# A change to a kernel

A Trainium2 kernel in Tile. Each change is traced through the code before it is run; then its result is given, and at the end why.

## The kernel

This version passes the check below. Parts that the changes do not touch are left out, as marked.

~~~python
from contextlib import ExitStack
import concourse.bass as bass
import concourse.tile as tile
from concourse import mybir
from concourse.bass import ds
from concourse.masks import make_identity
from concourse._compat import with_exitstack
F32 = mybir.dt.float32
I32 = mybir.dt.int32
BF16 = mybir.dt.bfloat16
AF = mybir.ActivationFunctionType
ALU = mybir.AluOpType
AX = mybir.AxisListType
PSUM = bass.MemoryType.PSUM
DRAM = bass.MemoryType.DRAM
P = 128
NEG = -3.0e38
NEGT = -1.0e30
class InOrder:
    def __init__(self, tc, engine):
        self.tc, self.engine = tc, engine
    def __getattr__(self, name):
        call = getattr(self.engine, name)
        def pinned(*args, **kwargs):
            made = call(*args, **kwargs)
            self.tc.keep_in_program_order(made)
            return made
        return pinned
def fast_gnn(tc, ctx, sh, io, y_d):
    nc = tc.nc
    x, src, dst = io["x"], io["src"], io["dst"]
    ident, ones_row, ones_col = sh["ident"], sh["ones_row"], sh["ones_col"]
    TN, NT = sh["TN"], len(sh["rows"])
    N, D = x.shape
    KC = D // P
# ... lines 36 to 38 left out
    BN, NB, BR = TN, NT, TN + 1
    C = NB * BR
    R = 2
    NR = NB * R
    K0 = 7
    LINES = 6
    TB = 3
    CAPS = (34, 15, 12, 11, 9, 8, 7, 5, 4, 2)
    W = 64
    NBIN = 40
    G = 4
    FRW = max(w for w in range(64, 200) if NE % w == 0)
    NF = NE // FRW
    dram = ctx.enter_context(tc.tile_pool(name="fdram", bufs=1, space=DRAM))
    keep = ctx.enter_context(tc.tile_pool(name="fkeep", bufs=1))
    dve, act, pe, pool, sp = (InOrder(tc, e) for e in (nc.vector, nc.scalar, nc.tensor, nc.gpsimd, nc.sync))
# ... lines 55 to 60 left out
    acc = keep.tile([P, NT, D], F32, name="acc")
    ohs = keep.tile([P, NT, NR * TN], BF16, name="ohs")
    yT = ohs.rearrange("p t n -> p (t n)")[:, :2 * KC * N].bitcast(F32).rearrange("p (c n) -> p c n", c=KC)
    flag_i = keep.tile([1, 1], I32, name="flag_i")
    gctx = ctx.enter_context(ExitStack())
    gw = gctx.enter_context(tc.tile_pool(name="gw", bufs=1))
    gk = gctx.enter_context(tc.tile_pool(name="gwork", bufs=2))
    hp = gctx.enter_context(tc.tile_pool(name="hist", bufs=4))
    small = gctx.enter_context(tc.tile_pool(name="small", bufs=3))
    ps_t = gctx.enter_context(tc.tile_pool(name="ps_t", bufs=2, space=PSUM))
    ps_m = gctx.enter_context(tc.tile_pool(name="ps_m", bufs=2, space=PSUM))
    ps_q = gctx.enter_context(tc.tile_pool(name="ps_q", bufs=2, space=PSUM))
# ... lines 73 to 77 left out
    scratch = hp.tile([P, G * D], F32, name="hb")
# ... lines 79 to 91 left out
    taken = [0]
# ... lines 93 to 97 left out
        part = lent[:, taken[0]:taken[0] + size]
# ... lines 99 to 101 left out
    pool.iota(node, pattern=[[TN, NT]], base=0, channel_multiplier=1,
              allow_small_or_imprecise_dtypes=True)
# ... lines 104 to 110 left out
    pool.iota(iota_w, pattern=[[1, W]], base=0, channel_multiplier=0,
              allow_small_or_imprecise_dtypes=True)
    bins = iota_w[:, :NBIN]
    iota_p = gw.tile([P, 1], F32, name="iota_p")
    pool.iota(iota_p, pattern=[[0, 1]], base=0, channel_multiplier=1,
              allow_small_or_imprecise_dtypes=True)
    top_c = gw.tile([P, NB, R], F32, name="top_c")
    pool.iota(top_c, pattern=[[-BR, NB], [0, R]], base=C, channel_multiplier=0,
              allow_small_or_imprecise_dtypes=True)
    none_c = gw.tile([P, NB, R], F32, name="none_c")
    pool.iota(none_c, pattern=[[-BR, NB], [0, R]], base=C - BN, channel_multiplier=0,
              allow_small_or_imprecise_dtypes=True)
    after = borrowed(TN)
    pool.memset(after, 1.0)
    pool.affine_select(out=after, in_=after, compare_op=ALU.is_equal, fill=0.0, base=-1,
                       pattern=[[-1, TN]], channel_multiplier=1)
# ... lines 127 to 136 left out
    pool.affine_select(out=lower_b, in_=lower_b, compare_op=ALU.is_gt, fill=0.0, base=0,
                       pattern=[[1, TN]], channel_multiplier=-1)
# ... lines 139 to 142 left out
    negrow = gk.tile([P, D], F32, name="line", bufs=LINES)[0:1, :]
    pool.memset(negrow, NEGT)
    zerorow = gk.tile([P, D], F32, name="line", bufs=LINES)[0:1, :]
    pool.memset(zerorow, 0.0)
    xh = gw.tile([P, NT, 3, D], BF16, name="xh")
    negh = gk.tile([P, D], F32, name="line", bufs=LINES)[0:1, :].bitcast(BF16)
# ... lines 149 to 151 left out
    for k in range(3):
        part = negh[:, :D] if k == 0 else negh[:, D:]
# ... lines 154 to 159 left out
    weights = [[None] * 3, [None] * 3]
# ... lines 161 to 169 left out
        weights[layer][2] = wrel
# ... lines 171 to 176 left out
    pfr = ps_m.tile([P, D], F32, name="pm")
# ... lines 178 to 190 left out
    found = hp.tile([P, G * D], F32, name="hb").bitcast(I32)[:, :NT * FRW].rearrange(
        "p (t j) -> p t j", j=FRW)
# ... lines 193 to 207 left out
    shift = gw.tile([P, NT], F32, name="shift")
    def moments(t):
        st = small.tile([P, 6], F32, name="st")
# ... lines 211 to 230 left out
    def turned(rows, dest):
        pt = ps_t.tile([P, KC, P], F32, name="pt")
# ... lines 233 to 240 left out
    def root_part(layer, t):
        wr, br, _ = weights[layer]
        hT = gk.tile([P, KC, TN], F32, name="turn", bufs=3)
# ... lines 244 to 246 left out
        pm = ps_m.tile([P, D], F32, name="pm")
# ... lines 248 to 252 left out
        rt = gk.tile([P, D], F32, name="line", bufs=LINES)
        act.copy(rt[:TN], pm[:TN])
        sp.dma_start(root_d[layer][t * TN:(t + 1) * TN, :], rt[:TN])
    cnt = gw.tile([P, NT], F32, name="cnt")
# ... lines 257 to 285 left out
    pnx = ps_m.tile([P, D], F32, name="pm")
# ... lines 287 to 296 left out
    rest = borrowed(NT, W)
    left = gw.tile([P, NT], F32, name="left")
    def listed(t0, t1):
# ... lines 300 to 304 left out
        cand = hp.tile([P, G * D], F32, name="hb")[:, :NB * TB * W].rearrange(
# ... lines 306 to 320 left out
        for k in range(n):
            t = t0 + k
            pt = ps_t.tile([P, KC, P], F32, name="pt")
# ... lines 324 to 329 left out
        for t, _ in lts:
# ... lines 331 to 353 left out
    def gathers(rows):
        hb = hp.tile([P, G * D], F32, name="hb").rearrange("p (g d) -> p g d", g=G)
        for k, (table, *idx) in enumerate(rows):
            table, idx = (table, idx[0]) if len(idx) == 1 else (table_d[table], late_i[idx[0]][:, idx[1]:idx[1] + 1])
# ... lines 358 to 361 left out
    def wide():
        return gk.tile([P, 2, D], F32, name="wide", bufs=2)
    def merged(hb_g, aw, fresh):
        hb, g = hb_g
# ... lines 366 to 397 left out
        early.append([gathers(rows) for rows in grouped(own(0, t))])
# ... lines 399 to 417 left out
    ptot = ps_m.tile([P, D], F32, name="pm")
    pe.matmul(ptot[:TN, :NBIN], ones_b[:TN, :], cum[:TN, NT, :], start=True, stop=True)
    pos = ps_m.tile([P, D], F32, name="pm")
# ... lines 421 to 430 left out
    at = borrowed(NT, NBIN)
# ... lines 432 to 434 left out
    slot = gw.tile([P, NT], F32, name="slot")
# ... lines 436 to 442 left out
        for other in puts:
# ... lines 444 to 474 left out
    def block_steps(with_own):
        for t in range(NT):
            for b in range(NB):
                pq = ps_q.tile([P, R, D], F32, name="pq")
                for r in range(R):
                    oh = ohs[:BR, t, (b * R + r) * TN:(b * R + r + 1) * TN]
# ... lines 481 to 499 left out
    def first_phase(layer, lead, groups, lists, blocks, done):
        roots = in_turn([root_part(layer, t) for t in range(NT)])
        n_steps, given = NT * NB, 0
        def step():
            nonlocal done, given
# ... lines 505 to 508 left out
            next(blocks)
            done += 1
            while given < done * ROOT_PIECES * NT // n_steps:
                next(roots, None)
                given += 1
            next(blocks)
        while done < lead:
            step()
        for n, (rows, i, fresh, whole) in enumerate(groups):
# ... lines 518 to 522 left out
            if 2 * n > len(groups) and weights[layer][2] is None:
                load_rel(layer)
            hb_g = gathers(rows)
            while done < due:
                step()
            if fresh:
                aw = wide()
            if len(rows) < 4 and fresh:
                dve.tensor_max(aw[:TN, 0, :], hb_g[0][:TN, 0, :], hb_g[0][:TN, 1, :])
                assert len(rows) == 2
# ... lines 533 to 537 left out
        while done < n_steps:
            step()
        for _ in roots:
            pass
    def joined(aw, t):
        folded(aw, aw[:TN, 0, :])
        dve.tensor_max(acc[:TN, t, :], acc[:TN, t, :], aw[:TN, 0, :])
    def own_groups(layer, tiles):
        groups = []
        for t in tiles:
            parts_ = grouped(own(layer, t))
            for k, rows in enumerate(parts_):
                whole = (lambda aw, both, t=t: joined(aw, t)) if k + 1 == len(parts_) else None
                groups.append((rows, None, k == 0, whole))
        return groups
    def late_groups(layer):
        groups = []
        def kept(aw, both, i):
            ao = aw[:, 0, :]
            if both:
                ao = gk.tile([P, D], F32, name="line", bufs=LINES)
                folded(aw, ao[:TN])
            stored(late_d[i * TN:(i + 1) * TN, :], ao)
        for i in range(NT):
            parts_ = [[(layer, i, k) for k in range(CAPS[i])][j:j + G] for j in range(0, CAPS[i], G)]
            for k, rows in enumerate(parts_):
                whole = (lambda aw, both, i=i: kept(aw, both, i)) if k + 1 == len(parts_) else None
                groups.append((rows, i, k == 0, whole))
# ... lines 566 to 571 left out
    def conv(layer, t, agT):
        pm = ps_m.tile([P, D], F32, name="pm")
        for c in range(KC):
            pe.matmul(pm[:TN], agT[:, c, :], weights[layer][2][:, c, :], start=(c == 0), stop=False)
        pe.matmul(pm[:TN], ident[:TN, :TN], ahead.pop(t)[:TN], start=False, stop=True)
        return pm
    def hidden(t, pm):
        row = gk.tile([P, D], F32, name="line", bufs=LINES)
        act.activation(row[:TN], pm[:TN], AF.Relu)
        stored(table_d[1][t * BR:t * BR + BN, :], row)
        fetch_root(0, t + 3)
        yield from parts(t, row[:TN], dve)
    def residual(t, pm):
        xt = gk.tile([P, D], F32, name="line", bufs=LINES)
        sp.dma_start(xt[:TN], x[t * TN:(t + 1) * TN, :])
        fetch_root(1, t + 3)
        yield
        dve.scalar_tensor_tensor(acc[:TN, t, :], pm[:TN], 0.0, xt[:TN], op0=ALU.max, op1=ALU.add)
        moments(t)
        spread(t, t + 1)
        yield
        inverted(t, t + 1)
        yn = gk.tile([P, D], F32, name="line", bufs=LINES)
        normed(t, yn[:TN])
        stored(y_d[t * TN:(t + 1) * TN, :], yn)
# ... lines 597 to 602 stand in the diff
            for g in list(going):
                if next(g, True):
                    going.remove(g)
        def own_rest(t):
            aw = wide()
            for k, rows in enumerate(grouped(own(layer, t))):
                merged(gathers(rows), aw, k == 0)
            joined(aw, t)
        def backs(tiles):
            hb, _ = gathers([(late_d, slot_i[:, t:t + 1]) for t in tiles])
            for k, t in enumerate(tiles):
                dve.tensor_max(acc[:TN, t, :], acc[:TN, t, :], hb[:TN, k, :])
        def turn(t):
            turns[t] = gk.tile([P, KC, TN], F32, name="turn", bufs=3)
            turned(acc[:TN, t, :], turns[t])
        def ended(*tiles):
            for t in tiles:
# ... lines 620 to 623 left out
                g = finish(t, conv(layer, t, turns.pop(t)))
                next(g)
                on()
                going.append(g)
# ... lines 628 to 642 left out
        beside()
# ... lines 644 to 646 left out
        while going:
            on()
    pbad = ps_m.tile([P, D], F32, name="pm")
    pe.matmul(pbad[:1, :1], bads, ones_col, start=True, stop=True)
    dve.tensor_scalar(flag_i, pbad[:1, :1], 1.0, None, op0=ALU.min)
    first_phase(0, 6, late_groups(0) + own_groups(0, range(KEPT, EARLY)), set(),
                block_steps(set(range(KEPT))), 0)
    load_root(1)
    ready_steps = 5
    blocks = block_steps(set())
    def begun():
        for _ in range(2 * ready_steps):
            next(blocks)
    second_phase(0, hidden, begun)
# ... lines 661 to 669 stand in the diff
    ident, ones_row, ones_col = sh["ident"], sh["ones_row"], sh["ones_col"]
    TN, rows = sh["TN"], sh["rows"]
    NT = len(rows)
    N, D = x.shape
    KC = D // P
    NP = NT * P
    LE = src.shape[1]
    NE = P * LE
    EPS = 1e-5
    G = 4
    keep = ctx.enter_context(tc.tile_pool(name="keep", bufs=1))
    dram = ctx.enter_context(tc.tile_pool(name="dram", bufs=1, space=DRAM))
    xs = keep.tile([P, NT, D], F32, name="xs")
    yT = keep.tile([P, KC, N], F32, name="yT")
    gctx = ctx.enter_context(ExitStack())
    keep = gctx.enter_context(tc.tile_pool(name="wkeep", bufs=1))
    lane0 = keep.tile([P, 1], F32, name="lane0")
    nc.gpsimd.iota(lane0, pattern=[[0, 1]], base=0, channel_multiplier=LE,
                   allow_small_or_imprecise_dtypes=True)
    node = keep.tile([P, NT], F32, name="gnode")
    nc.gpsimd.iota(node, pattern=[[P, NT]], base=0, channel_multiplier=1,
                   allow_small_or_imprecise_dtypes=True)
    end_i = keep.tile([P, NT], I32, name="end_i")
    has = keep.tile([P, NT], F32, name="has")
    src_i = keep.tile([P, LE], I32, name="src_i")
    negm = keep.tile([P, LE], F32, name="negm")
    head_i = keep.tile([P, 1], I32, name="head_i")
    m_full = keep.tile([P, KC, P], F32, name="m_full")
    m_cont = keep.tile([P, KC, P], F32, name="m_cont")
    src_d = dram.tile([NE, 1], I32, name="src_d")
    dst_d = dram.tile([NE, 1], I32, name="dst_d")
    src_l = src_d.rearrange("(p j) o -> p (j o)", j=LE)
    dst_l = dst_d.rearrange("(p j) o -> p (j o)", j=LE)
    xn_d = dram.tile([N, D], F32, name="xn_d")
    h1_d = dram.tile([N, D], F32, name="h1_d")
    hist_d = [dram.tile([P, LE, D], F32, name=f"hist{i}_d") for i in range(2)]
    for t in range(NT):
        r = rows[t]
        nc.scalar.dma_start(xs[:r, t, :], x[t * P:t * P + r, :])
    nc.sync.dma_start(src_l, src)
    nc.sync.dma_start(dst_l, dst)
    with tc.tile_pool(name="srt", bufs=1) as sp, tc.tile_pool(name="srt2", bufs=2) as sp2, \
            tc.tile_pool(name="srt_ps", bufs=1, space=PSUM) as pp:
        d_i = sp.tile([P, LE], I32, name="d_i")
        nc.sync.dma_start(d_i, dst)
        pl_i = sp.tile([P, 1], I32, name="pl_i")
# ... lines 716 to 723 left out
        nc.vector.scalar_tensor_tensor(junk[:, 1:], df[:, 1:], 0.0, df[:, :LE - 1],
                                       op0=ALU.add, op1=ALU.is_lt, accum_out=bad[:, 0:1])
        nc.vector.tensor_tensor(bad[:, 1:2], df[:, 0:1], plf, op=ALU.is_lt)
# ... lines 727 to 730 left out
        trips = sp.tile([1, 1], I32, name="trips")
        nc.vector.tensor_scalar(trips, pbad, 1.0, float(LE), op0=ALU.min, op1=ALU.mult)
        n_trips = nc.values_load(trips[0:1, 0:1], min_val=0, max_val=LE)
        ids = sp.tile([P, NP], F32, name="ids")
        nc.gpsimd.iota(ids, pattern=[[1, NP]], base=0, channel_multiplier=0,
                       allow_small_or_imprecise_dtypes=True)
# ... lines 737 to 740 left out
        nc.gpsimd.affine_select(out=lower, in_=lower, compare_op=ALU.is_gt, fill=0.0, base=0,
                                pattern=[[1, P]], channel_multiplier=-1)
        count = sp.tile([P, NP], F32, name="count")
        nc.vector.memset(count, 0.0)
        place = sp.tile([P, NP], F32, name="place")
        pieces = [(c0, min(512, NP - c0)) for c0 in range(0, NP, 512)]
        dst_c = dst.rearrange("p j -> (p j)").rearrange("(c p) -> c p", p=P)
        src_c = src.rearrange("p j -> (p j)").rearrange("(c p) -> c p", p=P)
        def onehot(i):
            dc = sp2.tile([P, 1], I32, name="dc")
# ... lines 751 to 753 left out
            oh = sp2.tile([P, NP], F32, name="oh")
            nc.vector.tensor_scalar(oh, ids, dcf, None, op0=ALU.is_equal)
            return dc, oh
        def columns(oh, lhs, name):
            ps = pp.tile([P, 3, 512], F32, name=name)
            for k, (c0, w) in enumerate(pieces):
                nc.tensor.matmul(ps[:, k, :w], lhs, oh[:, c0:c0 + w], start=True, stop=True)
            return ps.rearrange("p a b -> p (a b)")[:, :NP]
        with tc.For_i(0, n_trips, 1) as i:
            dc, oh = onehot(i)
            tot = columns(oh, ones, "tot")
            nc.vector.tensor_add(count, count, tot)
        nc.vector.tensor_tensor_scan(place, count, count, 0.0, op0=ALU.add, op1=ALU.max)
        nc.vector.tensor_sub(place, place, count)
        with tc.For_i(0, n_trips, 1) as i:
            sc = sp2.tile([P, 1], I32, name="sc")
            nc.scalar.dma_start(sc, src_c[ds(i, 1), :].rearrange("o p -> p o"))
            dc, oh = onehot(i)
            tot = columns(oh, ones, "tot")
            ear = columns(oh, lower, "ear")
            at = sp2.tile([P, NP], F32, name="at")
# ... lines 775 to 786 left out
    with tc.tile_pool(name="seg", bufs=1) as sp, tc.tile_pool(name="seg2", bufs=2) as sp2, \
            tc.tile_pool(name="seg_ps", bufs=2, space=PSUM) as pp:
# ... lines 789 to 826 left out
        lane_i = sp.tile([P, NT], I32, name="lane_i")
# ... lines 828 to 841 left out
        nc.vector.scalar_tensor_tensor(le, lane, float(LE), le, op0=ALU.mult, op1=ALU.add)
        nc.vector.tensor_scalar(end_i, le, -1.0, 0.0, op0=ALU.add, op1=ALU.max)
    small = gctx.enter_context(tc.tile_pool(name="gsmall", bufs=3))
    ps_t = gctx.enter_context(tc.tile_pool(name="gps_t", bufs=2, space=PSUM))
    ps_m = gctx.enter_context(tc.tile_pool(name="gps_m", bufs=3, space=PSUM))
    def normalized(t, dest):
        r = rows[t]
        st = small.tile([P, 6], F32, name="st")
# ... lines 850 to 857 left out
    def transposed(t, rowsap, dest):
        r = rows[t]
        pt = ps_t.tile([P, KC, P], F32, name="pt")
# ... lines 861 to 863 left out
    with tc.tile_pool(name="ggw", bufs=1) as gw, tc.tile_pool(name="ggwork", bufs=2) as gk, \
            tc.tile_pool(name="ghist", bufs=7) as hp:
        weights = []
        for i, (rel, b, root) in enumerate(((io["w1_rel_t"], io["b1"], io["w1_root_t"]), (io["w2_rel_t"], io["b2"], io["w2_root_t"]))):
# ... lines 868 to 873 left out
            weights.append((wroot, brow, wrel))
        rootp = gw.tile([P, NT, D], F32, name="rootp")
        def root_part(layer, t):
            wroot, brow, _ = weights[layer]
            r = rows[t]
            pm = ps_m.tile([P, D], F32, name="pm")
            for c in range(KC):
                nc.tensor.matmul(pm[:r], yT[:, c, t * P:t * P + r], wroot[:, c, :],
                                 start=(c == 0), stop=False)
            nc.tensor.matmul(pm[:r], ones_row[:, :r], brow, start=False, stop=True)
            nc.scalar.copy(rootp[:r, t, :], pm[:r])
        def walk(layer, table):
            hd = hist_d[layer]
            prev = None
            for j0 in range(0, LE, G):
                g = min(G, LE - j0)
                hb = hp.tile([P, G, D], F32, name="hb")
                for k in range(g):
                    j = j0 + k
                    nc.gpsimd.indirect_dma_start(
                        out=hb[:, k, :], out_offset=None, in_=table[:, :],
                        in_offset=bass.IndirectOffsetOnAxis(ap=src_i[:, j:j + 1], axis=0))
# ... lines 896 to 901 left out
        def join(layer, tail):
            flat = hist_d[layer].rearrange("p j d -> (p j) d")
            pt = ps_t.tile([P, KC, P], F32, name="pt")
            for c in range(KC):
                nc.tensor.transpose(pt[:, c, :], tail[:, c * P:(c + 1) * P], ident)
            tt = gk.tile([P, KC * P], F32, name="tt", bufs=1)
            nc.scalar.copy(tt, pt.rearrange("p c n -> p (c n)"))
# ... lines 909 to 915 left out
            pb = ps_t.tile([P, KC, P], F32, name="pt")
            for c in range(KC):
                nc.tensor.transpose(pb[:, c, :], cin[:, c * P:(c + 1) * P], ident)
            hr = gk.tile([P, D], F32, name="hr", bufs=1)
            off = bass.IndirectOffsetOnAxis(ap=head_i[:, 0:1], axis=0)
            nc.gpsimd.indirect_dma_start(out=hr[:, :], out_offset=None, in_=flat, in_offset=off)
            nc.vector.tensor_max(hr, hr, pb.rearrange("p c n -> p (c n)"))
            nc.gpsimd.indirect_dma_start(out=flat, out_offset=off, in_=hr[:, :], in_offset=None)
        def conv(layer, t):
            flat = hist_d[layer].rearrange("p j d -> (p j) d")
            r = rows[t]
            ag = gk.tile([P, D], F32, name="ag", bufs=3)
            nc.gpsimd.indirect_dma_start(
                out=ag[:, :], out_offset=None, in_=flat,
                in_offset=bass.IndirectOffsetOnAxis(ap=end_i[:, t:t + 1], axis=0))
# ... lines 931 to 933 left out
            pm = ps_m.tile([P, D], F32, name="pm")
            for c in range(KC):
                nc.tensor.matmul(pm[:r], agT[:, c, :r], weights[layer][2][:, c, :],
                                 start=(c == 0), stop=(c == KC - 1))
            hs = gk.tile([P, D], F32, name="hs", bufs=3)
            nc.vector.tensor_add(hs[:r], pm[:r], rootp[:r, t, :])
            return hs
        for t in range(NT):
            r = rows[t]
# ... lines 943 to 945 left out
            transposed(t, xn, yT[:, :, t * P:t * P + r])
# ... lines 947 to 949 left out
        for t in range(NT):
            r = rows[t]
# ... lines 952 to 954 left out
            transposed(t, hs, yT[:, :, t * P:t * P + r])
        for t in range(NT):
            root_part(1, t)
        tail = walk(1, h1_d)
        join(1, tail)
        for t in range(NT):
            r = rows[t]
            hs = conv(1, t)
            nc.vector.scalar_tensor_tensor(xs[:r, t, :], hs[:r], 0.0, xs[:r, t, :],
                                           op0=ALU.max, op1=ALU.add)
            yn = gk.tile([P, D], F32, name="xn", bufs=3)
            normalized(t, yn)
            nc.sync.dma_start(y_d[t * P:t * P + r, :], yn[:r])
# ... lines 968 to 1195 stand in the diff
    tc: tile.TileContext,
    x: bass.AP,
    src: bass.AP,
    dst: bass.AP,
    w1_rel_t: bass.AP,
    b1: bass.AP,
    w1_root_t: bass.AP,
    w2_rel_t: bass.AP,
    b2: bass.AP,
    w2_root_t: bass.AP,
    wr: bass.AP,
    fw1: bass.AP,
    fb1_t: bass.AP,
    fw2: bass.AP,
    fb2: bass.AP,
    out: bass.AP,
):
    nc = tc.nc
    N, D = x.shape
    io = {"x": x, "src": src, "dst": dst, "w1_rel_t": w1_rel_t, "b1": b1, "w1_root_t": w1_root_t,
          "w2_rel_t": w2_rel_t, "b2": b2, "w2_root_t": w2_root_t}
    const = ctx.enter_context(tc.tile_pool(name="const", bufs=1))
    dram = ctx.enter_context(tc.tile_pool(name="ydram", bufs=1, space=DRAM))
    y_d = [dram.tile([N, D], F32, name=f"y{i}_d") for i in range(2)]
    ident = const.tile([P, P], F32, name="ident")
    make_identity(nc, ident)
    ones_row = const.tile([1, P], F32, name="ones_row")
    nc.vector.memset(ones_row, 1.0)
    ones_col = const.tile([P, 1], F32, name="ones_col")
    nc.vector.memset(ones_col, 1.0)
    sh = {"ident": ident, "ones_row": ones_row, "ones_col": ones_col,
          "wr": wr, "fw1": fw1, "fb1_t": fb1_t, "fw2": fw2, "fb2": fb2}
    TN = 125
    assert N % TN == 0
    fast = dict(TN=TN, rows=[TN] * (N // TN))
# ... lines 1231 to 1244 stand in the diff
    from concourse.bass_utils import run_bass_kernel_spmd as run
    a = {k: np.asarray(v) for k, v in inputs.items()}
    n, d = a["x"].shape
    n_edges = a["src"].shape[0]
    lanes = -(-n_edges // P)
    pad = P * lanes - n_edges
    def padded(v, fill):
        return np.concatenate([v, np.full((pad,), fill, v.dtype)]).reshape(P, lanes)
    def flipped(w):
        return np.ascontiguousarray(w.T)
    e, f = a["L0_ffn_b1"].shape
    given = {
        "x": a["x"],
        "src": padded(a["src"], 0),
# ... lines 1259 to 1265 left out
        "wr": a["L0_ffn_Wr"],
        "fw1": a["L0_ffn_W1"],
        "fb1_t": flipped(a["L0_ffn_b1"].reshape(e * (f // P), P)),
        "fw2": a["L0_ffn_W2"],
        "fb2": a["L0_ffn_b2"],
# ... lines 1271 to 1273 left out
    for name, v in given.items():
        v = np.ascontiguousarray(v)
        arrays[f"in_{name}"] = v
        args.append(nc.dram_tensor(f"in_{name}", v.shape, mybir.dt.from_np(v.dtype), kind="ExternalInput").ap())
    args.append(nc.dram_tensor("out_0", (n, d), F32, kind="ExternalOutput").ap())
# ... lines 1279 to 1282 left out
~~~

## The check

Each version is built for the chip and then run in the instruction-level simulator with its race detector on. The run must end, and the outputs must be finite and agree with the reference within bounds. A version can fail by a data race, a semaphore race, a deadlock, NaN or inf, wrong values, a read of memory that it has not written, or a refusal by the build. The simulator fills memory that was never written with NaN and refuses most reads of bytes that still belong to an earlier tile. Tile gives a tile its slot at its first write; tiles of one tag take their slots in the order in which the code first writes them, while other ready work may be reordered; a deadlock over slots is found when the kernel is built.

## Change 1, to the kernel above

~~~diff
--- before.py
+++ after.py
@@ -597,6 +597,8 @@
         yield
         turned(yn[:TN], yT[:, :, t * TN:(t + 1) * TN])
         yield
+        head["logits"](t, ps_q.tile([P, R, D], F32, name="pq")[:, 0, :])
+        yield
     def second_phase(layer, finish, beside):
         going, turns = [], {}
         def on():
@@ -661,9 +663,11 @@
     for t in range(3):
         fetch_row(1, t)
     first_phase(1, 10, late_groups(1) + own_groups(1, range(EARLY)), set(range(NT)), blocks, ready_steps)
+    spare = ohs.rearrange("p t n -> p (t n)").bitcast(F32)[:, KC * N:]
+    head = routing_head(tc, sh, spare, yT)
     second_phase(1, residual, lambda: None)
     gctx.close()
-    return acc, yT, flag_i
+    return acc, yT, flag_i, head
 def general_gnn(tc, ctx, sh, io, y_d):
     nc = tc.nc
     x, src, dst = io["x"], io["src"], io["dst"]
@@ -968,228 +972,309 @@
             transposed(t, yn, yT[:, :, t * P:t * P + r])
     gctx.close()
     return xs, yT
-def expert_choice(tc, ctx, sh, xs, yT, y_d, out):
+DENSE = 2
+def pinned(tc):
     nc = tc.nc
-    ident, node_tile, rows = sh["ident"], sh["TN"], sh["rows"]
+    return [InOrder(tc, e) for e in (nc.vector, nc.scalar, nc.tensor, nc.gpsimd, nc.sync)]
+def routing_head(tc, sh, spare, yT):
+    dve, act, pe, pool, sp = pinned(tc)
     wr, fw1, fb1_t, fw2, fb2 = sh["wr"], sh["fw1"], sh["fb1_t"], sh["fw2"], sh["fb2"]
+    E, D, F = fw1.shape
+    KC, FC = D // P, F // P
+    TN, rows = sh["TN"], sh["rows"]
+    NT = len(rows)
+    N = sum(rows)
+    R = P // E
+    taken = 0
+    def take(n, dtype=F32):
+        nonlocal taken
+        words = n if dtype in (F32, I32) else (n + 1) // 2
+        part = spare[:, taken:taken + words]
+        taken += words
+        return part if dtype == F32 else part.bitcast(dtype)[:, :n]
+    head = {}
+    wr_s = take(KC * E).rearrange("p (c e) -> p c e", c=KC)
+    sp.dma_start(wr_s, wr.rearrange("(c p) e -> p c e", p=P))
+    dense = []
+    for e in range(DENSE):
+        w1 = take(KC * F).rearrange("p (c f) -> p c f", c=KC)
+        sp.dma_start(w1, fw1[e].rearrange("(c p) f -> p c f", p=P))
+        w2 = take(FC * D).rearrange("p (c d) -> p c d", c=FC)
+        sp.dma_start(w2, fw2[e].rearrange("(c p) d -> p c d", p=P))
+        dense.append((w1, w2))
+    fb1_s = take(E * FC)
+    sp.dma_start(fb1_s, fb1_t)
+    fb2_s = take(D)
+    dve.memset(fb2_s, 0.0)
+    for e in range(E):
+        sp.dma_start(fb2_s[e * R:e * R + 1, :], fb2[e:e + 1, :])
+    wr_rep = take(KC * P).rearrange("p (c e r) -> p c e r", c=KC, r=R)
+    alike = take(P)
+    pool.memset(alike, 1.0)
+    alike_v = alike.rearrange("p (e r) -> p e r", r=R)
+    pool.affine_select(out=alike_v, in_=alike_v, compare_op=ALU.is_ge, fill=0.0, base=0,
+                       pattern=[[-R, E], [0, R]], channel_multiplier=1)
+    pool.affine_select(out=alike_v, in_=alike_v, compare_op=ALU.is_ge, fill=0.0, base=R - 1,
+                       pattern=[[R, E], [0, R]], channel_multiplier=-1)
+    lane_i = take(1, I32)
+    pool.iota(lane_i, pattern=[[0, 1]], base=0, channel_multiplier=1)
+    cand = take(8, I32)
+    for i, shift in enumerate((26, 22, 18, 14, 10, 6, 2, 0)):
+        dve.tensor_single_scalar(cand[:, i:i + 1], lane_i, R - 1 if shift else 3, op=ALU.bitwise_and)
+        if shift:
+            dve.tensor_single_scalar(cand[:, i:i + 1], cand[:, i:i + 1], shift, op=ALU.logical_shift_left)
+    lanes_b = take(P, BF16)
+    pool.iota(lanes_b, pattern=[[1, P]], base=0, channel_multiplier=0,
+              allow_small_or_imprecise_dtypes=True)
+    lane_f = take(1)
+    pool.iota(lane_f, pattern=[[0, 1]], base=0, channel_multiplier=1,
+              allow_small_or_imprecise_dtypes=True)
+    tile_f = take(NT)
+    pool.iota(tile_f, pattern=[[1, NT]], base=0, channel_multiplier=0,
+              allow_small_or_imprecise_dtypes=True)
+    pay = take(NT * E * 5, BF16).rearrange("p (n k) -> p n k", k=5)
+    pay4 = pay.rearrange("p (t e) k -> p t e k", e=E)
+    dve.tensor_copy(pay[:, :, 0], lane_f[:, 0:1].to_broadcast([P, NT * E]))
+    dve.tensor_copy(pay4[:, :, :, 1], tile_f.unsqueeze(2).to_broadcast([P, NT, E]))
+    for c in range(KC):
+        pool.tensor_copy(wr_rep[:, c], wr_s[:, c].unsqueeze(2).to_broadcast([P, E, R]))
+    tops = take(NT)
+    prob = take(N)
+    def logits(t, pl):
+        r = rows[t]
+        for c in range(KC):
+            pe.matmul(pl[:, :r], wr_rep[:, c].rearrange("p e r -> p (e r)"),
+                      yT[:, c, t * TN:t * TN + r], start=(c == 0), stop=(c == KC - 1))
+        act.copy(prob[:, t * TN:t * TN + r], pl[:, :r])
+        dve.reduce_max(tops[:, t:t + 1], prob[:, t * TN:t * TN + r], axis=AX.X)
+    head.update(fb1_s=fb1_s, fb2_s=fb2_s, alike=alike, cand=cand, lanes_b=lanes_b, pay=pay, prob=prob,
+                tops=tops, dense=dense, logits=logits)
+    return head
+def head_words(sh):
+    E, D, F = sh["fw1"].shape
+    NT, N = len(sh["rows"]), sum(sh["rows"])
+    return (D // P * E + DENSE * 2 * D // P * F + E * (F // P) + D + D + P + 9 + P // 2 + 1 + 2 * NT
+            + NT * E * 5 // 2 + N)
+def expert_choice(tc, ctx, sh, xs, yT, y_d, out, head):
+    nc = tc.nc
+    dve, act, pe, pool, sp = pinned(tc)
+    ident, rows, TN = sh["ident"], sh["rows"], sh["TN"]
+    fw1, fw2 = sh["fw1"], sh["fw2"]
     E, D, F = fw1.shape
     N = out.shape[0]
     KC = D // P
     FC = F // P
-    TN = node_tile
     NT = len(rows)
     CAP = min(512, N)
+    CC = CAP // P
     R = P // E
-    chunks = []
-    step = (N + 2) // 3
-    for c0 in range(0, N, step):
-        chunks.append((c0, min(step, N - c0)))
+    fb1_s, fb2_s, alike, cand = head["fb1_s"], head["fb2_s"], head["alike"], head["cand"]
+    lanes_b, pay, prob = head["lanes_b"], head["pay"], head["prob"]
     rp = ctx.enter_context(tc.tile_pool(name="route", bufs=1))
     rp2 = ctx.enter_context(tc.tile_pool(name="route2", bufs=2))
-    fwp = ctx.enter_context(tc.tile_pool(name="fwp", bufs=2))
+    fwp = ctx.enter_context(tc.tile_pool(name="fwp", bufs=3))
     ps_t = ctx.enter_context(tc.tile_pool(name="fps_t", bufs=2, space=PSUM))
-    ps_m = ctx.enter_context(tc.tile_pool(name="fps_m", bufs=3, space=PSUM))
+    ps_m = ctx.enter_context(tc.tile_pool(name="fps_m", bufs=4, space=PSUM))
     ps_x = ctx.enter_context(tc.tile_pool(name="ps_x", bufs=1, space=PSUM))
-    wr_s = rp.tile([P, KC, E], F32, name="wr_s")
-    nc.sync.dma_start(wr_s, wr.rearrange("(c p) e -> p c e", p=P))
-    wr_rep = rp.tile([P, KC, E, R], F32, name="wr_rep")
-    for c in range(KC):
-        nc.gpsimd.tensor_copy(wr_rep[:, c], wr_s[:, c].unsqueeze(2).to_broadcast([P, E, R]))
-    alike = rp.tile([P, P], F32, name="alike")
-    nc.gpsimd.memset(alike, 1.0)
-    alike_v = alike.rearrange("p (e r) -> p e r", r=R)
-    nc.gpsimd.affine_select(out=alike_v, in_=alike_v, compare_op=ALU.is_ge, fill=0.0, base=0,
-                            pattern=[[-R, E], [0, R]], channel_multiplier=1)
-    nc.gpsimd.affine_select(out=alike_v, in_=alike_v, compare_op=ALU.is_ge, fill=0.0, base=R - 1,
-                            pattern=[[R, E], [0, R]], channel_multiplier=-1)
-    lane_i = rp.tile([P, 1], I32, name="lane_ii")
-    nc.gpsimd.iota(lane_i, pattern=[[0, 1]], base=0, channel_multiplier=1)
-    cand = rp.tile([P, 8], I32, name="rcand")
-    for i, shift in enumerate((26, 22, 18, 14, 10, 6, 2, 0)):
-        nc.vector.tensor_single_scalar(cand[:, i:i + 1], lane_i, R - 1 if shift else 3,
-                                       op=ALU.bitwise_and)
-        if shift:
-            nc.vector.tensor_single_scalar(cand[:, i:i + 1], cand[:, i:i + 1], shift,
-                                           op=ALU.logical_shift_left)
-    lanes_b = rp.tile([P, P], BF16, name="lanes_b")
-    nc.gpsimd.iota(lanes_b, pattern=[[1, P]], base=0, channel_multiplier=0,
-                   allow_small_or_imprecise_dtypes=True)
-    fb1_s = rp.tile([P, E * FC], F32, name="fb1_s")
-    nc.scalar.dma_start(fb1_s, fb1_t)
-    fb2_s = rp.tile([P, D], F32, name="fb2_s")
-    nc.vector.memset(fb2_s, 0.0)
-    for e in range(E):
-        nc.scalar.dma_start(fb2_s[e * R:e * R + 1, :], fb2[e:e + 1, :])
-    prob = rp.tile([P, N], F32, name="prob")
-    sm = rp.tile([P, 12], F32, name="sm")
-    pls = []
-    for k, (c0, w) in enumerate(chunks):
-        pl = ps_m.tile([P, D], F32, name="pm")
-        for c in range(KC):
-            nc.tensor.matmul(pl[:, :w], wr_rep[:, c, :, :].rearrange("p e r -> p (e r)"),
-                             yT[:, c, c0:c0 + w], start=(c == 0), stop=(c == KC - 1))
-        nc.vector.reduce_max(sm[:, k:k + 1], pl[:, :w], axis=AX.X)
-        pls.append(pl)
-    nc.vector.reduce_max(sm[:, 3:4], sm[:, 0:len(chunks)], axis=AX.X)
-    nc.vector.tensor_scalar_mul(sm[:, 4:5], sm[:, 3:4], -1.0)
-    nc.vector.memset(sm[:, 5:8], 0.0)
-    for k, (c0, w) in enumerate(chunks):
-        nc.scalar.activation(prob[:, c0:c0 + w], pls[k][:, :w], AF.Exp, bias=sm[:, 4:5],
-                             accum_out=sm[:, 5 + k:6 + k])
-    nc.vector.reduce_sum(sm[:, 8:9], sm[:, 5:8], axis=AX.X)
-    nc.vector.reciprocal(sm[:, 9:10], sm[:, 8:9])
-    nc.vector.tensor_scalar_mul(prob, prob, sm[:, 9:10])
-    pcol = rp.tile([P, NT, E], F32, name="pcol")
-    nc.vector.memset(pcol, 0.0)
-    def by_token(of, into, only=None):
+    weights = {}
+    def fetch(e):
+        if e < E:
+            w1 = fwp.tile([P, KC, F], F32, name="w1")
+            sp.dma_start(w1, fw1[e].rearrange("(c p) f -> p c f", p=P))
+            w2 = fwp.tile([P, FC, D], F32, name="w2")
+            sp.dma_start(w2, fw2[e].rearrange("(c p) d -> p c d", p=P))
+            weights[e] = (w1, w2)
+    for e in range(DENSE, DENSE + 2):
+        fetch(e)
+    res = [rp.tile([P, NT, D], F32, name=f"res{e}") for e in range(DENSE)]
+    step = (N + 2) // 3
+    chunks = [(c0, min(step, N - c0)) for c0 in range(0, N, step)]
+    def dense_steps():
+        for e in range(DENSE):
+            w1, w2 = head["dense"][e]
+            hT = [rp2.tile([P, KC, CAP], F32, name="yselT").rearrange("p c n -> p (c n)") for f in range(FC)]
+            for c0, w in chunks:
+                for f in range(FC):
+                    ph = ps_m.tile([P, D], F32, name="pm")
+                    for k in range(KC):
+                        pe.matmul(ph[:, :w], w1[:, k, f * P:(f + 1) * P], yT[:, k, c0:c0 + w],
+                                  start=(k == 0), stop=(k == KC - 1))
+                    act.activation(hT[f][:, c0:c0 + w], ph[:, :w], AF.Gelu,
+                                   bias=fb1_s[:, e * FC + f:e * FC + f + 1])
+                    yield
+            for t in range(NT):
+                r = rows[t]
+                po = ps_m.tile([P, D], F32, name="pm")
+                for f in range(FC):
+                    pe.matmul(po[:r], hT[f][:, t * TN:t * TN + r], w2[:, f, :],
+                              start=(f == 0), stop=(f == FC - 1))
+                act.copy(res[e][:r, t, :], po[:r])
+                if t % 2:
+                    yield
+    steps = dense_steps()
+    def beside(n=1):
+        for _ in range(n):
+            next(steps, None)
+    sm = rp.tile([P, 4], F32, name="sm")
+    dve.reduce_max(sm[:, 0:1], head["tops"], axis=AX.X)
+    dve.tensor_scalar_mul(sm[:, 1:2], sm[:, 0:1], -1.0)
+    dve.memset(sm[:, 2:3], 0.0)
+    act.activation(prob, prob, AF.Exp, bias=sm[:, 1:2], accum_out=sm[:, 2:3])
+    beside(2)
+    dve.reciprocal(sm[:, 3:4], sm[:, 2:3])
+    dve.tensor_scalar_mul(prob, prob, sm[:, 3:4])
+    def by_token(of, into, each=lambda: None):
         for t in range(NT):
             r = rows[t]
             pt = ps_t.tile([P, KC, P], F32, name="pt")
-            nc.tensor.transpose(pt[:r, 0, :], of[:, t * TN:t * TN + r], ident)
-            nc.scalar.copy(into[:r, t, :],
-                           pt[:r, 0, :].rearrange("p (e r) -> p e r", r=R)[:, :, 0])
-    by_token(prob, pcol)
-    pay = rp.tile([P, NT * E, 5], BF16, name="pay")
-    pay4 = pay.rearrange("p (t e) k -> p t e k", e=E)
-    lane_f = rp.tile([P, 1], F32, name="lane_f")
-    nc.gpsimd.iota(lane_f, pattern=[[0, 1]], base=0, channel_multiplier=1,
-                   allow_small_or_imprecise_dtypes=True)
-    nc.vector.tensor_copy(pay[:, :, 0], lane_f[:, 0:1].to_broadcast([P, NT * E]))
-    tile_f = rp.tile([P, NT], F32, name="tile_f")
-    nc.gpsimd.iota(tile_f, pattern=[[1, NT]], base=0, channel_multiplier=0,
-                   allow_small_or_imprecise_dtypes=True)
-    nc.vector.tensor_copy(pay4[:, :, :, 1], tile_f.unsqueeze(2).to_broadcast([P, NT, E]))
-    rest = rp.tile([P, NT, E], F32, name="rest")
-    nc.vector.tensor_copy(pay4[:, :, :, 2], pcol)
-    nc.vector.tensor_sub(rest, pcol, pay4[:, :, :, 2])
-    nc.vector.tensor_copy(pay4[:, :, :, 3], rest)
-    nc.vector.tensor_sub(rest, rest, pay4[:, :, :, 3])
-    nc.vector.tensor_copy(pay4[:, :, :, 4], rest)
+            pe.transpose(pt[:r, 0, :], of[:, t * TN:t * TN + r], ident)
+            act.copy(into[:r, t, :], pt[:r, 0, :].rearrange("p (e r) -> p e r", r=R)[:, :, 0])
     base = rp.tile([P, 1], I32, name="base")
-    nc.vector.memset(base, 0)
+    dve.memset(base, 0)
+    pcol = rp.tile([P, NT, E], F32, name="pcol")
+    dve.memset(pcol, 0.0)
+    at = rp.tile([P, NT, E], F32, name="at")
+    dve.memset(at, 0.0)
     jk = rp.tile([P, N], F32, name="jk")
     for i, shift in enumerate((26, 22, 18, 14, 10, 6, 2, 0)):
         last = shift == 0
         bound = rp2.tile([P, 1], I32, name="bound")
-        nc.vector.tensor_tensor(bound, base, cand[:, i:i + 1], op=ALU.bitwise_or)
+        dve.tensor_tensor(bound, base, cand[:, i:i + 1], op=ALU.bitwise_or)
         cnt = rp2.tile([P, 1], F32, name="cnt")
-        nc.vector.tensor_scalar(jk, prob, bound.bitcast(F32), None, op0=ALU.is_ge,
-                                op1=ALU.add, accum_out=cnt)
+        dve.tensor_scalar(jk, prob, bound.bitcast(F32), None, op0=ALU.is_ge,
+                          op1=ALU.add, accum_out=cnt)
         sat = rp2.tile([P, 1], F32, name="sat")
-        nc.vector.tensor_single_scalar(sat, cnt, CAP - 0.5, op=ALU.is_gt)
+        dve.tensor_single_scalar(sat, cnt, CAP - 0.5, op=ALU.is_gt)
         pn = ps_x.tile([P, 1], F32, name="pn")
-        nc.tensor.matmul(pn, alike, sat, start=True, stop=True)
+        pe.matmul(pn, alike, sat, start=True, stop=True)
+        if i == 0:
+            by_token(prob, pcol)
+        else:
+            beside()
         step_i = rp2.tile([P, 1], I32, name="step_i")
         by = 0.25 if last else 1.0
-        nc.vector.tensor_scalar(step_i, pn, by, -1.0, op0=ALU.mult, op1=ALU.add)
+        dve.tensor_scalar(step_i, pn, by, -1.0, op0=ALU.mult, op1=ALU.add)
         if shift:
-            nc.vector.tensor_single_scalar(step_i, step_i, shift, op=ALU.logical_shift_left)
-        nc.vector.tensor_tensor(base, base, step_i, op=ALU.bitwise_or)
+            dve.tensor_single_scalar(step_i, step_i, shift, op=ALU.logical_shift_left)
+        dve.tensor_tensor(base, base, step_i, op=ALU.bitwise_or)
     bar = base.bitcast(F32)
     chosen = rp.tile([P, N], F32, name="chosen")
     place = rp.tile([P, N], F32, name="place")
     room = rp.tile([P, 2], F32, name="room")
-    nc.vector.tensor_scalar(chosen, prob, bar, None, op0=ALU.is_gt, op1=ALU.add,
-                            accum_out=room[:, 0:1])
-    nc.vector.tensor_scalar(room[:, 1:2], room[:, 0:1], -1.0, float(CAP), op0=ALU.mult, op1=ALU.add)
-    nc.vector.tensor_scalar(jk, prob, bar, None, op0=ALU.is_equal)
-    nc.vector.tensor_tensor_scan(place, jk, jk, 0.0, op0=ALU.add, op1=ALU.max)
-    nc.vector.scalar_tensor_tensor(jk, place, room[:, 1:2], jk, op0=ALU.is_le, op1=ALU.mult)
-    nc.vector.tensor_add(chosen, chosen, jk)
-    nc.vector.tensor_tensor_scan(place, chosen, chosen, 0.0, op0=ALU.add, op1=ALU.max)
-    nc.vector.scalar_tensor_tensor(place, place, float(2 * N), chosen, op0=ALU.subtract, op1=ALU.mult)
-    nc.vector.tensor_mul(chosen, chosen, prob)
-    for t in range(NT):
-        r = rows[t]
-        po = ps_m.tile([P, D], F32, name="pm")
-        nc.tensor.matmul(po[:r], chosen[:, t * TN:t * TN + r], fb2_s, start=True, stop=True)
-        nc.vector.tensor_add(xs[:r, t, :], xs[:r, t, :], po[:r])
-        nc.sync.dma_start(out[t * TN:t * TN + r, :], xs[:r, t, :])
-    at = rp.tile([P, NT, E], F32, name="at")
-    nc.vector.memset(at, 0.0)
+    dve.tensor_scalar(chosen, prob, bar, None, op0=ALU.is_gt, op1=ALU.add, accum_out=room[:, 0:1])
+    dve.tensor_scalar(room[:, 1:2], room[:, 0:1], -1.0, float(CAP), op0=ALU.mult, op1=ALU.add)
+    dve.tensor_scalar(jk, prob, bar, None, op0=ALU.is_equal)
+    dve.tensor_tensor_scan(place, jk, jk, 0.0, op0=ALU.add, op1=ALU.max)
+    dve.scalar_tensor_tensor(jk, place, room[:, 1:2], jk, op0=ALU.is_le, op1=ALU.mult)
+    dve.tensor_add(chosen, chosen, jk)
+    dve.tensor_tensor_scan(place, chosen, chosen, 0.0, op0=ALU.add, op1=ALU.max)
+    dve.scalar_tensor_tensor(place, place, float(2 * N), chosen, op0=ALU.subtract, op1=ALU.mult)
+    beside(4)
     by_token(place, at)
-    nc.vector.tensor_scalar_add(at, at, float(2 * N) - 1.0)
-    CC = CAP // P
+    pay4 = pay.rearrange("p (t e) k -> p t e k", e=E)
+    left = rp.tile([P, NT, E], F32, name="left_e")
+    dve.tensor_mul(chosen, chosen, prob)
+    dve.tensor_copy(pay4[:, :, :, 2], pcol)
+    dve.tensor_sub(left, pcol, pay4[:, :, :, 2])
+    dve.tensor_copy(pay4[:, :, :, 3], left)
+    dve.tensor_sub(left, left, pay4[:, :, :, 3])
+    dve.tensor_copy(pay4[:, :, :, 4], left)
+    dve.tensor_scalar_add(at, at, float(2 * N) - 1.0)
     at2 = at.rearrange("p t e -> p (t e)")
+    gate = rp.tile([P, NT, E], F32, name="gate")
+    dve.scalar_tensor_tensor(gate, at, float(N), pcol, op0=ALU.is_lt, op1=ALU.mult)
     col = rp.tile([P, NT * E, CC], F32, name="col")
     acol = rp.tile([P, NT * E], F32, name="acol")
     for k in range(1, CC):
-        nc.vector.tensor_single_scalar(col[:, :, k], at2, k * P - 0.5, op=ALU.is_gt)
-    nc.vector.reduce_sum(acol, col[:, :, 1:], axis=AX.X)
-    nc.vector.scalar_tensor_tensor(at2, acol, float(-P), at2, op0=ALU.mult, op1=ALU.add)
+        dve.tensor_single_scalar(col[:, :, k], at2, k * P - 0.5, op=ALU.is_gt)
+    dve.reduce_sum(acol, col[:, :, 1:], axis=AX.X)
+    dve.scalar_tensor_tensor(at2, acol, float(-P), at2, op0=ALU.mult, op1=ALU.add)
     pays = rp.tile([P, NT, E, CC, 5], BF16, name="pays")
     paysv = pays.rearrange("p t e c k -> p (t e) c k")
     for k in range(CC):
-        nc.vector.tensor_single_scalar(col[:, :, k], acol, float(k), op=ALU.is_equal)
-        nc.vector.tensor_mul(paysv[:, :, k, :], pay,
-                             col[:, :, k].unsqueeze(2).to_broadcast([P, NT * E, 5]))
+        dve.tensor_single_scalar(col[:, :, k], acol, float(k), op=ALU.is_equal)
+        dve.tensor_mul(paysv[:, :, k, :], pay, col[:, :, k].unsqueeze(2).to_broadcast([P, NT * E, 5]))
     def listed(e):
         pi = ps_x.tile([P, CC * 5], F32, name="pi")
         for t in range(NT):
             oh = rp2.tile([P, P], BF16, name="oh", bufs=4)
-            nc.vector.tensor_scalar(oh, lanes_b, at[:, t, e:e + 1], None, op0=ALU.is_equal)
-            nc.tensor.matmul(pi, oh, pays[:, t, e, :, :].rearrange("p c k -> p (c k)"),
-                             start=(t == 0), stop=(t == NT - 1))
+            dve.tensor_scalar(oh, lanes_b, at[:, t, e:e + 1], None, op0=ALU.is_equal)
+            pe.matmul(pi, oh, pays[:, t, e, :, :].rearrange("p c k -> p (c k)"),
+                      start=(t == 0), stop=(t == NT - 1))
         got = rp2.tile([P, CC, 5], F32, name="got")
-        nc.vector.tensor_copy(got.rearrange("p c k -> p (c k)"), pi)
+        dve.tensor_copy(got.rearrange("p c k -> p (c k)"), pi)
         idx = rp2.tile([P, CC], I32, name="idx", bufs=3)
-        nc.vector.scalar_tensor_tensor(idx, got[:, :, 1], float(TN), got[:, :, 0],
-                                       op0=ALU.mult, op1=ALU.add)
+        dve.scalar_tensor_tensor(idx, got[:, :, 1], float(TN), got[:, :, 0], op0=ALU.mult, op1=ALU.add)
         val = rp2.tile([P, CC], F32, name="val", bufs=3)
-        nc.vector.tensor_add(val, got[:, :, 2], got[:, :, 3])
-        nc.vector.tensor_add(val, val, got[:, :, 4])
+        dve.tensor_add(val, got[:, :, 2], got[:, :, 3])
+        dve.tensor_add(val, val, got[:, :, 4])
         return idx, val
     def gathered(idx):
         ysel = rp2.tile([P, CC, D], F32, name="ysel")
         for c in range(CC):
-            nc.gpsimd.indirect_dma_start(
+            pool.indirect_dma_start(
                 out=ysel[:, c, :], out_offset=None, in_=y_d[:, :],
                 in_offset=bass.IndirectOffsetOnAxis(ap=idx[:, c:c + 1], axis=0))
         return ysel
+    def own_row(t):
+        r = rows[t]
+        po = ps_m.tile([P, D], F32, name="pm")
+        pe.matmul(po[:r], chosen[:, t * TN:t * TN + r], fb2_s, start=True, stop=True)
+        dve.tensor_add(xs[:r, t, :], xs[:r, t, :], po[:r])
+        for e in range(DENSE):
+            dve.scalar_tensor_tensor(xs[:r, t, :], res[e][:r, t, :], gate[:r, t, e:e + 1], xs[:r, t, :],
+                                     op0=ALU.mult, op1=ALU.add)
+        sp.dma_start(out[t * TN:t * TN + r, :], xs[:r, t, :])
+    adds = [[] for _ in range(E)]
     def expert(e, idx, val, ysel):
-        w1 = fwp.tile([P, KC, F], F32, name="w1")
-        nc.sync.dma_start(w1, fw1[e].rearrange("(c p) f -> p c f", p=P))
-        w2 = fwp.tile([P, FC, D], F32, name="w2")
-        nc.sync.dma_start(w2, fw2[e].rearrange("(c p) d -> p c d", p=P))
+        w1, w2 = weights.pop(e)
         yselT = rp2.tile([P, KC, CAP], F32, name="yselT")
         for c in range(CC):
             pt = ps_t.tile([P, KC, P], F32, name="pt")
             for k in range(KC):
-                nc.tensor.transpose(pt[:, k, :], ysel[:, c, k * P:(k + 1) * P], ident)
-            nc.scalar.copy(yselT[:, :, c * P:(c + 1) * P], pt)
+                pe.transpose(pt[:, k, :], ysel[:, c, k * P:(k + 1) * P], ident)
+            act.copy(yselT[:, :, c * P:(c + 1) * P], pt)
+        fetch(e + 2)
         hT = rp2.tile([P, FC, CAP], F32, name="hT")
         for f in range(FC):
             ph = ps_m.tile([P, D], F32, name="pm")
             for k in range(KC):
-                nc.tensor.matmul(ph[:, :CAP], w1[:, k, f * P:(f + 1) * P], yselT[:, k, :],
-                                 start=(k == 0), stop=(k == KC - 1))
-            nc.scalar.activation(hT[:, f, :], ph[:, :CAP], AF.Gelu,
-                                 bias=fb1_s[:, e * FC + f:e * FC + f + 1])
+                pe.matmul(ph[:, :CAP], w1[:, k, f * P:(f + 1) * P], yselT[:, k, :],
+                          start=(k == 0), stop=(k == KC - 1))
+            act.activation(hT[:, f, :], ph[:, :CAP], AF.Gelu,
+                           bias=fb1_s[:, e * FC + f:e * FC + f + 1])
+        yield
         for c in range(CC):
             po = ps_m.tile([P, D], F32, name="pm")
             for f in range(FC):
-                nc.tensor.matmul(po, hT[:, f, c * P:(c + 1) * P], w2[:, f, :],
-                                 start=(f == 0), stop=(f == FC - 1))
+                pe.matmul(po, hT[:, f, c * P:(c + 1) * P], w2[:, f, :],
+                          start=(f == 0), stop=(f == FC - 1))
             oo = rp2.tile([P, D], F32, name="oo", bufs=4)
-            nc.vector.tensor_scalar_mul(oo, po, val[:, c:c + 1])
-            add = nc.gpsimd.indirect_dma_start(
+            dve.tensor_scalar_mul(oo, po, val[:, c:c + 1])
+            add = pool.indirect_dma_start(
                 out=out[:, :], out_offset=bass.IndirectOffsetOnAxis(ap=idx[:, c:c + 1], axis=0),
                 in_=oo[:, :], in_offset=None, compute_op=ALU.add)
             adds[e].append(add.ins)
             for other in adds[e][:-1]:
                 tc.declare_no_dep(add.ins, other, reason="distinct rows")
-            for other in (adds[e - 1] if e else []):
+            for other in adds[e - 1]:
                 tc.add_manual_dep(add.ins, other.name, mybir.DependencyInfo(
                     mybir.DependencyClass.Sync, mybir.DependencyReason.DATA), reason="same rows")
-    adds = [[] for _ in range(E)]
-    made = listed(0)
+        yield
+    made = listed(DENSE)
     ysel = gathered(made[0])
-    for e in range(E):
-        now, made_now = ysel, made
+    beside(2 * len(chunks) * FC + NT)
+    for t in range(NT):
+        own_row(t)
+    for e in range(DENSE, E):
+        work = expert(e, *made, ysel)
         if e + 1 < E:
-            made = listed(e + 1)
-            ysel = gathered(made[0])
-        expert(e, *made_now, now)
+            nxt = listed(e + 1)
+            ysel_n = gathered(nxt[0])
+        next(work)
+        next(work)
+        if e + 1 < E:
+            made, ysel = nxt, ysel_n
 @with_exitstack
 def gnn_expert_choice_kernel(
     ctx: ExitStack,
@@ -1231,14 +1316,20 @@
     wide = dict(TN=P, rows=[min(P, N - t * P) for t in range((N + P - 1) // P)])
     flags = const.tile([1, 1], I32, name="flags")
     with ExitStack() as st:
-        xs, yT, flag_i = fast_gnn(tc, st, {**sh, **fast}, io, y_d[0])
+        xs, yT, flag_i, head = fast_gnn(tc, st, {**sh, **fast}, io, y_d[0])
         nc.vector.tensor_copy(flags, flag_i)
-        expert_choice(tc, st, {**sh, **fast}, xs, yT, y_d[0], out)
+        expert_choice(tc, st, {**sh, **fast}, xs, yT, y_d[0], out, head)
     n_again = nc.values_load(flags[0:1, 0:1], min_val=0, max_val=1)
     with tc.For_i(0, n_again, 1):
         with ExitStack() as st:
             xs, yT = general_gnn(tc, st, {**sh, **wide}, io, y_d[1])
-            expert_choice(tc, st, {**sh, **wide}, xs, yT, y_d[1], out)
+            both = {**sh, **wide}
+            spool = st.enter_context(tc.tile_pool(name="spare", bufs=1))
+            head = routing_head(tc, both, spool.tile([P, head_words(both)], F32, name="spare"), yT)
+            with tc.tile_pool(name="lps", bufs=2, space=PSUM) as lps:
+                for t in range(len(both["rows"])):
+                    head["logits"](t, lps.tile([P, D], F32, name="pl"))
+            expert_choice(tc, st, both, xs, yT, y_d[1], out, head)
 def kernel(**inputs):
     import numpy as np
     import concourse.bacc as bacc
~~~

### Trace

1. Hunks in order.
- `residual` gains a logits step on a `pq` tile plus a `yield`.
- `fast_gnn` makes `spare`, the tail of `ohs`, and a head after `first_phase(1, ...)`, and returns four values.
- `routing_head` carves constants, two experts' weights, `prob` and `tops` from `spare`. `head_words` gives its size.
- `expert_choice` pins its engines, runs experts 0 and 1 densely for all rows, and routes experts 2 to E-1. `fwp` goes to 3 bufs, `ps_m` to 4; `res`, `gate`, `left_e` are new.
- The caller passes the head. The general path allocates `spare` and a short `lps` pool.

2. Sizes. `CAPS` has ten entries and is indexed by `range(NT)`, so NT=10 and N=1250. `ph[:, :CAP]` on a `[P, D]` tile with CAP=512 in one bank gives D=512, KC=4. Four-bit steps with mask `R - 1` give R=16, E=8. F is not printed. The dense list holds FC live `yselT` tiles from two bufs, which suits F=256, FC=2; this value is inferred.

3. Does `spare` hold the head? `ohs` is 10·20·125 = 25000 BF16 = 12500 words; `yT` takes 4·1250 = 5000, leaving 7500. The takes are:
- 32 (`wr_s`), 4·1024 = 4096 (weights), 16 (`fb1_s`), 512 (`fb2_s`), 512 (`wr_rep`);
- 128 (`alike`), 1, 8, 64 (`lanes_b`), 1, 10, 200 (`pay`), 10 (`tops`), 1250 (`prob`).

The sum is 6840, below 7500. `head_words` gives 32+4096+16+512+512+128+9+64+1+20+200+1250 = 6840 too, so the general path fits exactly. Every part starts on a word, so F32, I32 and BF16 views are aligned.

4. Are one-hots in the tail still needed when the head overwrites them? `block_steps` reads `oh = ohs[:BR, t, ...]`. `first_phase(1, ..., ready_steps)` ends with `while done < n_steps: step()`, so done goes from 5 to 100 and each step takes both halves of a block. Those PE reads are emitted before `routing_head`, and the new writes go through views of the same tile, so they are tracked as write-after-read. Lines 620 to 646 are partly left out; the printed ones do not read `ohs`. The SP DMAs wait only for earlier emitted instructions, so the in-order queue gets no cycle from them.

5. Is `head` bound when `residual` runs? It is a local of `fast_gnn`, assigned before `second_phase(1, residual, ...)`; `hidden` does not use it. The generator yields None, so `next(g, True)` keeps it alive, and `while going: on()` drains the extra stage. Tile t's `turned` comes one stage before its logits. For t=9 the columns 1125 to 1249 are written, then read.

6. Logits. `pe.matmul(pl[:, :r], wr_rep..., yT[...])` has stationary [128,128], moving [128,125], and its output in the first 2 KiB half of `pq`: one bank, four K trips, start on c=0. ACT copies it to `prob` and DVE reduces `prob` into `tops[:, t]`. `wr_rep` is written by Pool from SBUF, so Pool touches no PSUM. All ten `tops` and 1250 `prob` columns exist before `reduce_max(sm[:, 0:1], head["tops"])`. In the general path the last tile has r = 98, covering 1152 to 1249. Closed.

7. PSUM. In `fast_gnn`: pt 2, pm 2, pq 2 of two banks, 8 banks, unchanged. In `expert_choice`: `ps_t` 2, `ps_m` 4, `ps_x` pn and pi 2, together 8. `lps` is closed before these open. No ninth bank.

8. SBUF in `expert_choice`, fast path, bytes per partition padded to 32.
- const: ident 512, ones_row 512, ones_col 32, flags 32 = 1088.
- fkeep: acc 20480, ohs 50016, flag 32 = 70528.
- route: res 40960; jk, chosen, place 15072; pcol, at, left_e, gate, acol 1600; col 1280; pays 3200; sm, base, room 96 = 62208.
- route2: yselT 16384, ysel 16384, hT 8192, oo 8192, oh 1024, got 192, idx and val 192, four scalars 256 = 50816.
- fwp: 3·8192 = 24576.

The total is 209216. The Trainium skill's SBUF page gives about 208 KiB usable, about 212,800 bytes, so about 3,600 bytes remain. Lines 55 to 60 could add to `fkeep`; they are left out and cannot be counted. The general path has 20480 + 20000 + 27360 = 67840 in place of 70528, which is smaller. The printed lines fit, narrowly.

9. Dense slots. Do four `yselT` tiles deadlock on two slots? Expert 0's two are first written at chunk 0, f=0 and f=1. Expert 1's list is made after expert 0's last `po` matmul is emitted, so its first writes wait for earlier PE work only. Each is viewed as [P, 2048] and columns 0 to 1249 are filled by chunks 417, 417, 416. The steps per expert are 6 + 5 = 11, so 22 in all. Taken before the end: 2 + 7 + 4 = 13; then `beside(2 * len(chunks) * FC + NT)` asks for 22 more, so the generator is exhausted before `own_row` and before expert 2 takes a `yselT`. `res` is fully written for rows [:r].

10. Search loop. `pn` has one buffer: the matmul writes it, `beside()` puts other matmuls after it, and DVE reads `pn` for `step_i`. The next `pn` matmul waits for that read. On i=0 `by_token(prob, pcol)` reads the normalised `prob`, whose scaling is emitted earlier on DVE. `pcol` is memset before. No cycle among PE, ACT and DVE.

11. Gate values. A chosen token has place = rank - 2N, so `at` = rank - 1 < 512; an unchosen one gets 2N - 1 = 2499. `is_lt` N=1250 separates them, and `gate` is formed before `scalar_tensor_tensor(at2, acol, ...)` rewrites `at`. Rows 125 to 127 have `pcol` 0. `chosen` is multiplied by `prob` after the scan and before `own_row` uses it for the bias. Dense output is Gelu(yW1+b1)W2 times gate, and the output bias comes from `fb2_s` for all eight experts, so nothing is doubled or omitted.

12. Routed slots. `fetch` loads 2 and 3; expert 2 fetches 4 into the third slot, expert 3 fetches 5 into expert 2's slot, whose matmuls came earlier. Experts 6 and 7 fetch nothing. `ysel`: listing 3 fills the second buffer before `next(work)` runs expert 2; listing 4 comes after expert 2 is emitted. `idx` and `val` have three. Both `next(work)` calls meet a yield, so all four scatters are emitted.

13. Output order. The Trainium skill's DMA page warns that an accumulate must wait for another access of the same bytes. `out` rows are stored on SP in `own_row` before any scatter is emitted, a tracked dependency. For e=2 `adds[1]` is empty; for e=3 the four adds of expert 2 are explicit Sync dependencies. Only adds of one expert, with distinct rows, are declared free.

14. Operands of the new instructions. `own_row` reads `res`, `gate`, `xs`, all from partition 0, so the Vector quadrant hazard does not arise. The Exp activation runs in place on SBUF with equal ranges. `dve.tensor_add` has one PSUM input. Pinning inside `tc.For_i` is new; `keep_in_program_order` is not shown, and the emitted order is itself feasible.

15. Forecast: no fault found in order, shapes, slots or values. The riskiest new access is the head's write into the tail of `ohs`, closed by `while done < n_steps: step()`. What remains is the margin of about 3,600 bytes with six unseen lines, the inferred F, and pinning in the loop. A pass is expected; a build refusal would be next.

Verdict before the run: it passes the check (chance of passing: 77 in 100).

### Result

The version passed the check.

## Why change 1 passed

A near version deadlocked:

~~~text
DeadlockException: Deadlock detected!
Tile hb_5000 (needed by I-5003, InstDMACopy from kernel.py::25) is waiting for a slot of tag 'hb' (without tag= or offset=, a tile's tag is its name) of pool 'hist' (bufs=4); all of that tag's slots are held by hb_4868, hb_4882, hb_4972, hb_4986.
Tile pm_4800 (needed by I-4801, InstMatmult from kernel.py::25) is waiting for a slot of tag 'pm' (without tag= or offset=, a tile's tag is its name) of pool 'ps_m' (bufs=2); all of that tag's slots are held by pm_4731, pm_4790.
If the tiles on a line above must be live at the same time, raise bufs= for their tag or give some of them another tag.
  line 1370, in kernel: with tile.TileContext(nc) as tc:
~~~

From that version to this one:

~~~diff
--- before.py
+++ after.py
@@ -598,5 +598,5 @@
         turned(yn[:TN], yT[:, :, t * TN:(t + 1) * TN])
         yield
-        head["logits"](t, ps_m.tile([P, D], F32, name="pm"))
+        head["logits"](t, ps_q.tile([P, R, D], F32, name="pq")[:, 0, :])
         yield
     def second_phase(layer, finish, beside):
~~~

The likeliest break was the new logits step in `residual`: one more PSUM tile inside a software pipeline whose engines are pinned in program order. `ended` emits `conv`, whose `pm` stays live until the next stage's `scalar_tensor_tensor` reads it. Then `on()` walks `going` oldest first. By the printed stages, when tile 4's `conv` is out, tile 0 reaches logits while the `pm` tiles of 3 and 4 are both unread.

In the near version the logits took a third `pm` from `ps_m` with bufs=2. Its matmul waited for tile 3's `pm`, which tile 3's `scalar_tensor_tensor` must read first. On DVE that instruction stands behind the logits' `reduce_max`, which waits for `act.copy`, which waits for that matmul: a cycle. The message shows the slot wait in it: `pm_4800`, needed by a matmult, waits while `pm_4731` and `pm_4790` hold both slots. Which tiles those are is likely 0, 3 and 4; the waiting `hb_5000` is likely a consequence.

This version writes `ps_q.tile([P, R, D], F32, name="pq")[:, 0, :]`. The only other printed user of `pq`, `block_steps`, has ended by then, and each logits tile is freed by its own copy. The deciding rule comes from the code's pinned order and the message's slots.

On a chip. No chip run of this version is shown, and a pass in the simulator leaves that open.

The trace in hindsight. The pass was forecast without closing the real risk. Step 6 checks the bank and operands of `pq`, and step 7 adds up banks; neither asks which unread `pm` tiles are live when logits run, so the reason for `pq` goes unseen. Step 5 has the stages and step 4 the end of `block_steps`, the two facts needed. Step 15 calls the tail of `ohs` the riskiest access instead.

Recounted: 6840 words, 209216 bytes with about 3,600 left, 22 dense steps. Steps 2, 3, 8 and 9 rest on inferred F and NT; steps 4 and 8 also on left-out lines, and step 14 on `keep_in_program_order`. The result settles the doubts about space and, for the build, about pinning in the loop; whether a simulated run entered the loop is not shown.

To carry over. When a stage is added to a pipeline of generators with engines pinned in program order, list the tiles of its PSUM tag that are still unread at that point, and if they hold all of the tag's slots, check that the read that is to free a slot for the new stage does not stand on its engine, or wait for work that stands on another, behind the new stage's own instructions.
